# A change to a kernel

A Trainium2 kernel in Tile. Each change is traced through the code before it is run; then its result is given, and at the end why.

## The inputs

The reference program's inputs, by name, type and shape:

~~~text
L0_attn_resid: float32 [4, 512, 512]
L0_attn_Wq: float32 [512, 512]
L0_attn_Wk: float32 [512, 128]
L0_attn_Wv: float32 [512, 128]
L0_attn_Wo: float32 [512, 512]
L0_ffn_W_gate: float32 [1376, 512]
L0_ffn_W_up: float32 [1376, 512]
L0_ffn_W_down: float32 [512, 1376]
~~~

## The kernel

This version passes the check below.

~~~python
import math
from collections import deque
from contextlib import ExitStack
import numpy as np
import concourse.bass as bass
import concourse.tile as tile
from concourse import mybir
from concourse.bass import ts
from concourse.masks import make_identity
from concourse._compat import with_exitstack
F32 = mybir.dt.float32
AF = mybir.ActivationFunctionType
ALU = mybir.AluOpType
PSUM = bass.MemoryType.PSUM
B, T, D = 4, 512, 512
NH, NKV, DH = 32, 8, 16
FF = 1376
P = 128
NT = T // P
NK = D // P
NF = (FF + P - 1) // P
EPS = 1e-5
MASKED = -1e30
BIG = 3.0e38
HEAD_ROWS = np.array(
    [
        (4 * (4 * t + r) + 2 * u + hf) * DH + d
        for t in range(2)
        for u in range(2)
        for r in range(4)
        for hf in range(2)
        for d in range(DH)
    ]
)
KEY_ROWS = np.array([(4 * t + r) * DH + d for r in range(4) for t in range(2) for d in range(DH)])
ROTATE = [16 * hf + (d + 8) % 16 for hf in range(2) for d in range(DH)]
SWAP = [(d + 16) % 32 for d in range(32)]
GROUPS = [(b, m, hf) for b in range(B) for m in range(4) for hf in range(2)]
def rope_table():
    f = np.float32
    idx = np.arange(0, DH, 2, dtype=f) / f(DH)
    freq = f(1.0 / (2.0 * math.pi)) * np.power(f(500000.0), -idx)
    factor, lo, hi, length = f(32.0), f(1.0), f(4.0), f(1024.0)
    scaled = np.where(freq < lo / length, freq / factor, freq)
    smooth = np.clip((length * freq - lo) / (hi - lo), f(0.0), f(1.0))
    mixed = (f(1.0) - smooth) * (freq / factor) + smooth * freq
    freq = np.where((freq >= lo / length) & (freq <= hi / length), mixed, scaled).astype(f)
    phase = f(2.0 * math.pi) * np.arange(T, dtype=f)[None, :] * freq[:, None]
    cos, sin = np.cos(phase), np.sin(phase)
    row = np.arange(P)
    d = row % DH
    sign = np.where(d < DH // 2, -1.0, 1.0).astype(f)[:, None]
    first = (row % 32 < DH).astype(f)[:, None]
    ones = [(row % 32 == at).astype(f)[:, None] for at in (16, 0)]
    return np.concatenate([cos[d % 8], sin[d % 8] * sign, first, f(1.0) - first, *ones], axis=1).astype(f)
@with_exitstack
def preln_block_kernel(
    ctx: ExitStack,
    tc: tile.TileContext,
    x: bass.AP,
    wq: bass.AP,
    wk: bass.AP,
    wv: bass.AP,
    wo: bass.AP,
    wg: bass.AP,
    wu: bass.AP,
    wd: bass.AP,
    rope: bass.AP,
    out: bass.AP,
):
    nc = tc.nc
    const = ctx.enter_context(tc.tile_pool(name="const", bufs=1))
    work = ctx.enter_context(tc.tile_pool(name="work", bufs=1))
    small = ctx.enter_context(tc.tile_pool(name="small", bufs=4))
    ps_sc = ctx.enter_context(tc.tile_pool(name="ps_sc", bufs=1, space=PSUM))
    ps_av = ctx.enter_context(tc.tile_pool(name="ps_av", bufs=1, space=PSUM))
    ps_mm = ctx.enter_context(tc.tile_pool(name="ps_mm", bufs=3, space=PSUM))
    dram = ctx.enter_context(tc.tile_pool(name="dram", bufs=1, space=bass.MemoryType.DRAM))
    ctx.enter_context(tc.manual_schedule())
    ident = const.tile([P, P], F32, name="ident")
    make_identity(nc, ident)
    neghalf = const.tile([P, 1], F32, name="neghalf")
    nc.gpsimd.memset(neghalf, -0.5)
    mask = const.tile([P, T], F32, name="mask")
    nc.gpsimd.memset(mask, 0.0)
    nc.gpsimd.affine_select(
        out=mask[:, T - P :],
        in_=mask[:, T - P :],
        compare_op=ALU.is_ge,
        fill=MASKED,
        base=0,
        pattern=[[-1, P]],
        channel_multiplier=1,
    )
    shared = const.tile([P, 3, 2, NK, P], F32, name="shared")
    flat = shared.rearrange("p a b k m -> p (a b k m)")
    wq_sb = flat[:, : NK * D].rearrange("p (k m) -> p k m", k=NK)
    wk_sb, wv_sb = shared[:, 2, 0, :, :], shared[:, 2, 1, :, :]
    wo_sb = const.tile([P, NK, D], F32, name="wo_sb")
    wd_sb = const.tile([P, NF, D], F32, name="wd_sb")
    rope_sb = const.tile([P, 2 * T + 4], F32, name="rope_sb")
    cos, sin = rope_sb[:, 0:T], rope_sb[:, T : 2 * T]
    first, second, one16, one0 = (rope_sb[:, 2 * T + n : 2 * T + n + 1] for n in range(4))
    halves = (first, second)
    low = [const.tile([P, 32], F32, name=f"low{n}") for n in range(3)]
    lowest = [dram.tile([P, 32], F32, name=f"lowest{n}") for n in range(2)]
    homes = [const.tile([P, NF, T], F32, name=f"home{n}") for n in range(3)] + [wd_sb]
    spill = dram.tile([P, NF, T], F32, name="spill")
    def values(n):
        return homes[n][:, 8:11, :].rearrange("p a c -> p (a c)").rearrange("p (j g d) -> p j g d", j=NT, g=NKV)
    cx = [const.tile([P, T], F32, name=f"cx{m}") for m in range(4)]
    e0 = const.tile([P, 4, T], F32, name="e0")
    e1 = const.tile([P, 4, T], F32, name="e1")
    e2 = const.tile([P, 4, 2 * P], F32, name="e2")
    xnTs = {"": const.tile([P, NK, T], F32, name="xnT")}
    xnTs[1] = homes[3][:, :NK, :]
    def xnT_of(b):
        return xnTs.get(b, xnTs[""])
    pairs = [ps_sc.tile([P, 2, T], F32, name=f"sc{n}") for n in range(2)]
    plain, less = pairs
    av = ps_av.tile([P, T], F32, name="av")
    def load_w(t, src):
        nc.sync.dma_start(out=t, in_=src.rearrange("(k p) m -> p k m", p=P))
    full = deque()
    thin = [True]
    def bank():
        while len(full) > 1:
            full.popleft()[1]()
        return ps_mm.tile([P, T], F32, tag="mm", name="mm")
    xr = {}
    def load_xr(b, i):
        t = work.tile([P, D], F32, tag="xr", name="xr", bufs=6)
        nc.sync.dma_start(out=t, in_=x[b, ts(i, P), :])
        xr[b, i] = t
    def statistics(src):
        st = small.tile([P, 6], F32, tag="st", name="st")
        mv = small.tile([P, 2], F32, tag="mv", name="mv")
        rstd = small.tile([P, 1], F32, tag="rstd", name="rstd")
        nc.vector.bn_stats(st, src)
        nc.vector.bn_aggr(mv, st)
        nc.vector.tensor_scalar(rstd, mv[:, 1:2], EPS, None, ALU.add)
        nc.gpsimd.tensor_tensor(rstd, rstd, neghalf, ALU.pow)
        return src, mv, rstd
    def normalised(dst, found):
        src, mv, rstd = found
        nc.vector.tensor_scalar(dst, src, mv[:, 0:1], rstd, ALU.subtract, ALU.mult)
    aside, later, later_act = deque(), deque(), deque()
    def do(queue, n=1):
        for _ in range(min(n, len(queue))):
            queue.popleft()[1]()
    def odd_steps(us, banks=True):
        while us > 0.4:
            others = (unread and later) or aside or later
            queue = (full or others) if banks else (others or full)
            if not queue:
                return
            us -= queue[0][0]
            do(queue)
    def transposed(xn, i, xnT):
        pt = bank()
        for k in range(NK):
            nc.tensor.transpose(pt[:, ts(k, P)], xn[:, ts(k, P)], ident)
        src = pt.rearrange("p (k q) -> p k q", k=NK)
        if i % 2 and not thin[0]:
            nc.vector.tensor_copy(xnT[:, :, ts(i, P)], src)
        else:
            nc.scalar.copy(xnT[:, :, ts(i, P)], src)
    def portions(products, finish, n=2, us=0.0):
        made = {}
        def part(a):
            if a == 0:
                made["ps"] = bank()
            for step in products[len(products) * a // n : len(products) * (a + 1) // n]:
                step(made["ps"])
            if a == n - 1:
                if thin[0]:
                    full.append((us, lambda: finish(made["ps"])))
                else:
                    finish(made["ps"])
        return [lambda a=a: part(a) for a in range(n)]
    def projected(w, m, xnT, finish):
        def product(ps, k):
            nc.tensor.matmul(ps, lhsT=w[:, k, ts(m, P)], rhs=xnT[:, k, :], start=k == 0, stop=k == NK - 1)
        steps = [lambda ps, k=k: product(ps, k) for k in range(NK)]
        return [(0.86, step) for step in portions(steps, finish, 4, 1.42)]
    def rotated(ps, dst, engine=nc.gpsimd):
        rot = work.tile([P, T], F32, tag="rot", name="rot", bufs=4)
        nc.vector.stream_shuffle(rot, ps, ROTATE)
        engine.tensor_tensor(rot, rot, sin, ALU.mult)
        nc.vector.tensor_tensor(dst, ps, cos, ALU.mult)
        engine.tensor_tensor(dst, dst, rot, ALU.add)
    def both_steps(measure, norm, tiles=range(NT)):
        for i in tiles:
            yield 1.05, lambda i=i: measure(i)
            if i > 0:
                yield 0.6, lambda i=i: norm(i - 1)
            if i == NT - 1:
                yield 0.6, lambda i=i: norm(i)
    def projections(b, n, early=False):
        home, xa, found, xn = homes[n], {}, {}, {}
        xnT = xnT_of(b)
        def load(i):
            if early:
                xa[i] = xr[b, i]
            else:
                xa[i] = work.tile([P, D], F32, tag="xa", name="xa", bufs=4)
                nc.sync.dma_start(out=xa[i], in_=x[b, ts(i, P), :])
        def measure(i):
            found[i] = statistics(xa[i])
        def norm(i):
            xn[i] = work.tile([P, D], F32, tag="xa", name="xa", bufs=4) if early else xa[i]
            normalised(xn[i], found[i])
        def keys():
            def finish(ps):
                kr = work.tile([P, T], F32, tag="rot", name="kr", bufs=4)
                rotated(ps, kr, nc.vector if early else nc.gpsimd)
                def spread():
                    ks = work.tile([P, T], F32, tag="rot", name="ks", bufs=4)
                    nc.vector.stream_shuffle(ks, kr, SWAP)
                    for t, hf, src in ((0, 0, kr), (1, 1, kr), (0, 1, ks), (1, 0, ks)):
                        nc.gpsimd.tensor_scalar(
                            home[:, 4 + 2 * t + hf, :], src, halves[hf], (one16, one0)[hf], ALU.mult, ALU.add
                        )
                if early:
                    spread()
                else:
                    aside.appendleft((0.75, spread))
            return projected(wk_sb, 0, xnT, finish)
        def vals():
            def product(ps, i, k):
                nc.tensor.matmul(
                    ps[:, ts(i, P)],
                    lhsT=xnT[:, k, ts(i, P)],
                    rhs=wv_sb[:, k, :],
                    start=k == 0,
                    stop=k == NK - 1,
                )
            def finish(ps):
                nc.scalar.copy(
                    values(n)[:, :, :, DH : 2 * DH].rearrange("p i g d -> p (i g) d"),
                    ps.rearrange("p (a d) -> p a d", d=DH),
                )
            steps = [lambda ps, i=i, k=k: product(ps, i, k) for i in range(NT) for k in range(NK)]
            return [(0.9, step) for step in portions(steps, finish, 4)]
        def queries(m):
            engine = nc.vector if early and m == 0 else nc.gpsimd
            return projected(wq_sb, m, xnT, lambda ps: rotated(ps, home[:, m, :], engine))
        def begin():
            for i in range(NT):
                load(i)
            aside.extend(both_steps(measure, norm))
        def tail(i):
            while i not in xn:
                do(aside)
            transposed(xn[i], i, xnT)
        turned = [(0.45, lambda i=i: tail(i)) for i in range(NT)]
        rest = [*keys(), *queries(0), *vals()]
        for m in range(1, 4):
            rest += queries(m)
        return (0.0, begin), turned, rest
    def attended(b):
        found, xn = {}, {}
        def measure(i):
            found[i] = statistics(xr[b, i])
        def norm(i):
            xn[i] = work.tile([P, D], F32, tag="xa", name="xn", bufs=4)
            normalised(xn[i], found[i])
        def outp(i):
            def product(ps, m):
                do(later, len(later))
                nc.tensor.matmul(ps, lhsT=cx[m][:, ts(i, P)], rhs=wo_sb[:, m, :], start=m == 0, stop=m == 3)
            def finish(ps):
                nc.vector.tensor_tensor(xr[b, i], ps, xr[b, i], ALU.add)
                aside.extend(both_steps(measure, norm, [i]))
            return [(1.72, step) for step in portions([lambda ps, m=m: product(ps, m) for m in range(4)], finish)]
        def tail(i):
            while i not in xn:
                do(aside)
            transposed(xn[i], i, xnTs[""])
        def begin():
            if (b, 0) not in xr:
                for i in range(NT):
                    load_xr(b, i)
        first = [(0.0, begin), *(step for i in range(NT) for step in outp(i))]
        return first, [(0.45, lambda i=i: tail(i)) for i in range(NT)]
    wgu = {}
    def load_f(c):
        if c >= B * NF or c in wgu:
            return
        f = c % NF
        n = min(P, FF - f * P)
        t = shared[:, c % 3, :, :, :]
        for a, w in enumerate((wg, wu)):
            load_w(t[:, a, :, :n], w[:, f * P : f * P + n])
        wgu[c] = t
    def hidden(b, n):
        gs = {}
        def half(f, a):
            c = b * NF + f
            m = min(P, FF - f * P)
            def product(ps, k):
                if a == 0 and k == 0:
                    load_f(c + 2)
                nc.tensor.matmul(
                    ps[:m, :], lhsT=wgu[c][:, a, k, :m], rhs=xnTs[""][:, k, :], start=k == 0, stop=k == NK - 1
                )
            def finish(ps):
                if a == 0:
                    gs[f] = work.tile([P, T], F32, tag="g", name="g", bufs=2)
                    nc.scalar.activation(gs[f][:m, :], ps[:m, :], AF.Tanh, scale=0.5)
                    nc.vector.scalar_tensor_tensor(gs[f][:m, :], gs[f][:m, :], 1.0, ps[:m, :], ALU.add, ALU.mult)
                else:
                    nc.vector.tensor_tensor(homes[n][:m, f, :], ps[:m, :], gs[f][:m, :], ALU.mult)
            return [(1.72, step) for step in portions([lambda ps, k=k: product(ps, k) for k in range(NK)], finish)]
        return [step for f in range(NF) for a in range(2) for step in half(f, a)]
    def down(b, n, tiles=range(NT)):
        py = {}
        def part(i, lo, hi):
            if lo == 0:
                py[i] = bank()
            for f in range(lo, hi):
                m = min(P, FF - f * P)
                nc.tensor.matmul(
                    py[i], lhsT=homes[n][:m, f, ts(i, P)], rhs=wd_sb[:m, f, :], start=f == 0, stop=f == NF - 1
                )
            if hi == NF:
                nc.vector.scalar_tensor_tensor(xr[b, i], py[i], 0.5, xr[b, i], ALU.mult, ALU.add)
                nc.sync.dma_start(out=out[b, ts(i, P), :], in_=xr[b, i])
        for i in tiles:
            for lo, hi in ((0, 2), (2, 4), (4, 6), (6, 8), (8, NF)):
                yield 0.858 * (hi - lo), lambda i=i, lo=lo, hi=hi: part(i, lo, hi)
    qa = {}
    def masked(g):
        if g >= len(GROUPS):
            return
        b, m, hf = GROUPS[g]
        qa[g] = work.tile([P, T], F32, tag="qa", name="qa", bufs=3)
        nc.gpsimd.tensor_scalar(qa[g], homes[HOME[b]][:, m, :], halves[hf], 1.0, ALU.mult, ALU.mult)
    def keys_of(g):
        b, m, hf = GROUPS[g]
        return homes[HOME[b]][:, 4 + 2 * (m // 2) + hf, :]
    def rows_of(r):
        return slice(32 * r, 32 * r + 32)
    def plain_score(g, r, i, dst):
        k = keys_of(g)[rows_of(r), : P * (i + 1)]
        nc.tensor.matmul(dst, lhsT=qa[g][rows_of(r), ts(i, P)], rhs=k, start=True, stop=True)
    def less_score(g, r, j, dst):
        k = keys_of(g)[rows_of(r), ts(j, P)]
        nc.tensor.matmul(dst, lhsT=k, rhs=qa[g][rows_of(r), P * j :], start=True, stop=True)
    def both_scores(h, g, visit):
        for c, i, j, heads in visit:
            for r in heads:
                if h < len(GROUPS):
                    plain_score(h, r, i, plain[:, r % 2, c : c + P * (i + 1)])
                else:
                    less_score(g, r, j, plain[:, r % 2, c : c + T - P * j])
            for r in (2, 3) if heads[0] == 0 else (0, 1):
                less_score(g, r, j, less[:, r % 2, c : c + T - P * j])
    def greatest(g, r, i, src):
        n = P * (i + 1)
        junk = work.tile([P, T], F32, tag="junk", name="junk")
        nc.vector.tensor_tensor_reduce(
            out=junk[:, :n],
            in0=src,
            in1=mask[:, T - n :],
            scale=-1.0,
            scalar=BIG,
            op0=ALU.add,
            op1=ALU.min,
            accum_out=low[g % 3][:, NT * r + i : NT * r + i + 1],
        )
    def all_greatest(h, visit):
        if h < len(GROUPS):
            for c, i, j, heads in visit:
                for r in heads:
                    greatest(h, r, i, plain[:, r % 2, c : c + P * (i + 1)])
    def last_visit(h, g):
        for r in range(4):
            less_score(g, r, 2, pairs[r // 2][:, r % 2, : 2 * P])
        for r in range(4):
            if h < len(GROUPS):
                plain_score(h, r, 1, pairs[r // 2][:, r % 2, 2 * P :])
        for n in (0, 1):
            heads = slice(2 * n, 2 * n + 2)
            exponentials(e2[:, heads, :], pairs[n][:, :, : 2 * P])
            causal(e2, 0, heads)
        masked(g + 3)
        if h < len(GROUPS):
            for r in range(4):
                greatest(h, r, 1, pairs[r // 2][:, r % 2, 2 * P :])
    def turned_round(g):
        if g >= len(GROUPS):
            return
        t = small.tile([P, 32], F32, tag="turned", name="turned", bufs=2)
        nc.vector.transpose(t, low[g % 3])
        nc.sync.dma_start(out=lowest[g % 2], in_=t)
    def laid_out(g):
        if g >= len(GROUPS):
            return
        rows = qa[g].rearrange("(r s) (i a q) -> r s i a q", r=4, i=NT, a=4)[:, 16 * (1 - GROUPS[g][2])]
        src = lowest[g % 2].rearrange("(a u r i) q -> u i r a q", a=4, u=2, r=4)[0]
        for i in range(NT):
            nc.sync.dma_start(out=rows[:, i], in_=src[i])
    def exponentials(dst, src):
        nc.scalar.activation(dst, src, AF.Exp, scale=1.0 / math.sqrt(DH))
    def causal(e, c, heads=slice(0, 4)):
        nc.gpsimd.affine_select(
            out=e[:, heads, c : c + P],
            in_=e[:, heads, c : c + P],
            compare_op=ALU.is_ge,
            fill=0.0,
            base=0,
            pattern=[[0, heads.stop - heads.start], [1, P]],
            channel_multiplier=-1,
        )
    us = {}
    unread = []
    def averages(g):
        b, m, hf = GROUPS[g]
        v = values(HOME[b])
        while unread:
            do(later)
        for j, e, c in ((0, e0, 0), (1, e1, 0), (3, e1, 3 * P), (2, e2, 0)):
            n = T - P * j
            for r in range(4):
                nc.tensor.matmul(
                    av[32 * r : 32 * r + 32, P * j :],
                    lhsT=v[:, j, 4 * (m // 2) + r, DH * (1 - hf) : DH * (3 - hf)],
                    rhs=e[:, r, c : c + n],
                    start=j == 0,
                    stop=j == 2,
                )
        def low_half():
            us[m] = work.tile([P, T], F32, tag="us", name="us", bufs=2)
            nc.scalar.mul(cx[m], av, first)
            nc.scalar.mul(us[m], av, second)
        def high_half():
            nc.vector.scalar_tensor_tensor(cx[m], av, second, cx[m], ALU.mult, ALU.add)
        def high_sums():
            unread.clear()
            nc.vector.scalar_tensor_tensor(us[m], av, first, us[m], ALU.mult, ALU.add)
        def inverse():
            us[m, "r"] = work.tile([P, T], F32, tag="inv", name="inv", bufs=2)
            nc.vector.stream_shuffle(us[m, "r"], us[m], SWAP)
        def reciprocal(n):
            r = us[m, "r"]
            nc.vector.reciprocal(r[:, ts(n, P)], r[:, ts(n, P)])
            if n % 2:
                at = ts(n // 2, 2 * P)
                nc.gpsimd.tensor_tensor(cx[m][:, at], cx[m][:, at], r[:, at], ALU.mult)
        if hf == 0:
            later_act.append((0.0, low_half))
        else:
            unread.append(m)
            later.extend(((0.75, high_half), (0.75, high_sums), (0.75, inverse)))
            later.extend((0.9, lambda n=n: reciprocal(n)) for n in range(4))
    HOME = {0: 0, 1: 1, 2: 2, 3: 1}
    def load_columns(t, src, lo, hi):
        nc.sync.dma_start(out=t[:, :, lo:hi], in_=src[:, lo:hi].rearrange("(k p) m -> p k m", p=P))
    for i in range(NT):
        load_xr(0, i)
    load_w(wk_sb, wk)
    nc.sync.dma_start(out=rope_sb, in_=rope)
    load_columns(wq_sb, wq, 0, P)
    (begin1, turned1, rest1), (begin2, turned2, rest2), (begin3, turned3, rest3) = (
        projections(b, b) for b in range(1, B)
    )
    begin, turned, start = projections(0, 0, early=True)
    begin[1]()
    do(aside, len(aside))
    begin1[1]()
    load_w(wv_sb, wv)
    load_columns(wq_sb, wq, P, D)
    load_w(wo_sb, wo)
    for t in low:
        nc.gpsimd.memset(t, 0.0)
    nc.gpsimd.memset(values(0), 1.0)
    thin[0] = False
    for cost, step in turned:
        step()
    for cost, step in start[:2]:
        step()
    do(aside, len(aside))
    for cost, step in start[2:8]:
        step()
    masked(0)
    masked(1)
    for n in range(1, 4):
        nc.gpsimd.memset(values(n), 1.0)
    for cost, step in start[8:12]:
        step()
    low_heads, high_heads = (0, 1), (2, 3)
    visits = (
        ((0, 3, 0, low_heads),),
        ((0, 3, 0, high_heads),),
        ((0, 2, 1, low_heads), (3 * P, 0, 3, low_heads)),
        ((0, 2, 1, high_heads), (3 * P, 0, 3, high_heads)),
    )
    def fill(steps, upto, done):
        while steps and done + steps[0][0] / 2 <= upto:
            cost, step = steps.popleft()
            step()
            done += cost
            if not thin[0]:
                do(aside, 2)
        return done
    thin[0] = True
    opening = deque([*start[12:], *turned1, *rest1[:8]])
    each = sum(cost for cost, _ in opening) / 6
    done = 0.0
    for h in range(2):
        for n, entries in enumerate((((0, 3),), ((0, 2), (3 * P, 0)), ((0, 1),))):
            for c, i in entries:
                for r in range(4):
                    plain_score(h, r, i, pairs[r // 2][:, r % 2, c : c + P * (i + 1)])
            for r in range(4):
                for c, i in entries:
                    greatest(h, r, i, pairs[r // 2][:, r % 2, c : c + P * (i + 1)])
            if n == 2:
                turned_round(h)
            odd_steps((1.5, 1.0, 2.7)[n])
            done = fill(opening, each * (3 * h + n + 1), done)
        if h == 0:
            laid_out(0)
            masked(2)
    for cost, step in opening:
        step()
    def slot(b, steps):
        steps = deque(steps)
        total = sum(cost for cost, _ in steps)
        done, part = 0.0, 0.0
        groups = range(8 * b, 8 * b + 8)
        thin[0] = b == 0
        def gap():
            nonlocal done, part
            part += total / 32
            done = fill(steps, part, done)
        for g in groups:
            h = g + 2
            if g % 8 == 7:
                do(aside, len(aside))
            laid_out(g + 1)
            for n, visit in enumerate(visits):
                e = (e0, e0, e1, e1)[n]
                if h < len(GROUPS):
                    both_scores(h, g, visit)
                    exponentials(e[:, slice(0, 2) if n % 2 else slice(2, 4), :], less)
                elif n % 2 == 0:
                    both_scores(h, g, visit)
                    exponentials(e[:, 2:4, :], less)
                    exponentials(e[:, 0:2, :], plain)
                if n == 1:
                    causal(e0, 0)
                if n == 3:
                    causal(e1, 0)
                    causal(e1, 3 * P)
                all_greatest(h, visit)
                if n == 2:
                    do(later_act)
                odd_steps((1.9, 1.9, 1.7, 1.7)[n], n < 3)
                gap()
            last_visit(h, g)
            turned_round(h)
            averages(g)
            odd_steps(1.4)
        thin[0] = False
        do(full, len(full))
        for cost, step in steps:
            step()
    def after(step):
        return 0.0, step
    def woven(before, others, behind):
        return [before[0], *others[:4], *before[1:], *others[4:-1], *behind, others[-1]]
    def spilled():
        nc.scalar.dma_start(out=spill, in_=homes[3])
    def load_down():
        whole = FF // P
        load_w(wd_sb[:, :whole, :], wd[: whole * P, :])
        nc.sync.dma_start(out=wd_sb[: FF - whole * P, whole, :], in_=wd[whole * P :, :])
    def restored():
        nc.scalar.dma_start(out=homes[1], in_=spill)
    slot(0, [begin2, *rest1[8:], *turned2, begin3, *rest2, *turned3, *rest3[:-12]])
    before, behind = attended(0)
    tiles = list(down(0, 0))
    cut = len(tiles) // 2
    firsts = after(lambda: (load_f(0), load_f(1)))
    layer = hidden(0, 0)
    slot(
        1,
        [
            before[0],
            *rest3[-12:-4],
            *before[1:],
            *rest3[-4:],
            firsts,
            *behind,
            *layer[:4],
            after(spilled),
            *layer[4:20],
            after(load_down),
            *layer[20:],
            *tiles[:cut],
        ],
    )
    before, behind = attended(1)
    tiles, others = list(down(1, 0)), tiles[cut:]
    slot(2, [after(restored), *woven(before, others, behind), *hidden(1, 0), *tiles[:cut]])
    before, behind = attended(2)
    tiles, others = list(down(2, 2)), tiles[cut:]
    slot(3, [*woven(before, others, behind), *hidden(2, 2), *tiles[:cut]])
    before, behind = attended(3)
    for cost, step in [*woven(before, tiles[cut:], behind), *hidden(3, 0), *down(3, 0)]:
        step()
        do(aside, 2)
def kernel(**inputs):
    import concourse.bacc as _bacc
    from concourse.bass_utils import run_bass_kernel_spmd as _run
    a = {name: np.asarray(v) for name, v in inputs.items()}
    arrays = {
        "x": a["L0_attn_resid"],
        "wq": a["L0_attn_Wq"][:, HEAD_ROWS],
        "wk": a["L0_attn_Wk"][:, KEY_ROWS],
        "wv": a["L0_attn_Wv"],
        "wo": a["L0_attn_Wo"][HEAD_ROWS, :],
        "wg": a["L0_ffn_W_gate"].T,
        "wu": a["L0_ffn_W_up"].T,
        "wd": a["L0_ffn_W_down"].T,
        "rope": rope_table(),
    }
    nc = _bacc.Bacc("TRN2", target_bir_lowering=False, num_devices=1)
    sent, args = {}, []
    for name, v in arrays.items():
        v = np.ascontiguousarray(v)
        sent[f"in_{name}"] = v
        args.append(nc.dram_tensor(f"in_{name}", v.shape, mybir.dt.from_np(v.dtype), kind="ExternalInput").ap())
    args.append(nc.dram_tensor("out_0", (B, T, D), F32, kind="ExternalOutput").ap())
    with tile.TileContext(nc) as tc:
        preln_block_kernel(tc, *args)
    r = _run(nc, [sent], core_ids=[0])
    return r.results[0]["out_0"]
~~~

## The check

Each version is built for the chip and then run in the instruction-level simulator with its race detector on. The run must end, and the outputs must be finite and agree with the reference within bounds. A version can fail by a data race, a semaphore race, a deadlock, NaN or inf, wrong values, a read of memory that it has not written, or a refusal by the build. The simulator fills memory that was never written with NaN and refuses most reads of bytes that still belong to an earlier tile. Tile gives a tile its slot at its first write; tiles of one tag take their slots in the order in which the code first writes them, while other ready work may be reordered; a deadlock over slots is found when the kernel is built. The race detector takes semaphore waits and drains, with what follows from them, as order. Queue order serves between TensorE's matmuls and transposes, except in the row-tile case below; on another engine it does not order a compute instruction's write after an earlier compute instruction's read, whatever the distance. It also counts as data races, when nothing orders them, two engines on one PSUM bank and 32-partition quadrant, reads included; two matmuls from different row tiles of one tiling mode into one bank and quadrant; and two Pool instructions in which different Q7 cores both read or both write the same 16 partitions, the cores being counted from each operand's start partition. A wait on an engine's compute instruction covers its earlier compute instructions. Most reads of SBUF or PSUM bytes last written under another tensor's name are refused, padding included.

## Change 1, to the kernel above

~~~diff
--- before.py
+++ after.py
@@ -112,10 +112,9 @@
     e0 = const.tile([P, 4, T], F32, name="e0")
     e1 = const.tile([P, 4, T], F32, name="e1")
     e2 = const.tile([P, 4, 2 * P], F32, name="e2")
-    xnTs = {"": const.tile([P, NK, T], F32, name="xnT")}
-    xnTs[1] = homes[3][:, :NK, :]
-    def xnT_of(b):
-        return xnTs.get(b, xnTs[""])
+    xnTs = [const.tile([P, NK, T], F32, name=f"xnT{n}") for n in range(2)]
+    xnT_of = {0: xnTs[0], 1: homes[3][:, :NK, :], 2: xnTs[0], 3: xnTs[1]}
+    flip = [dram.tile([D, T], F32, name=f"flip{n}") for n in range(2)]
     pairs = [ps_sc.tile([P, 2, T], F32, name=f"sc{n}") for n in range(2)]
     plain, less = pairs
     av = ps_av.tile([P, T], F32, name="av")
@@ -145,10 +144,17 @@
         src, mv, rstd = found
         nc.vector.tensor_scalar(dst, src, mv[:, 0:1], rstd, ALU.subtract, ALU.mult)
     aside, later, later_act = deque(), deque(), deque()
+    soon = deque()
     def do(queue, n=1):
         for _ in range(min(n, len(queue))):
             queue.popleft()[1]()
     def odd_steps(us, banks=True):
+        for n in range(len(soon)):
+            left, step = soon.popleft()
+            if left > 0:
+                soon.append((left - 1, step))
+            else:
+                aside.appendleft(step)
         while us > 0.4:
             others = (unread and later) or aside or later
             queue = (full or others) if banks else (others or full)
@@ -165,6 +171,15 @@
             nc.vector.tensor_copy(xnT[:, :, ts(i, P)], src)
         else:
             nc.scalar.copy(xnT[:, :, ts(i, P)], src)
+    def flipped(xn, i, n, dst):
+        t = work.tile([P, D], F32, tag="g", name="xt", bufs=2)
+        nc.vector.transpose(t, xn)
+        turned = flip[n].rearrange("(c d) (i r s) -> i r d c s", d=32, r=4, s=32)
+        for r in range(4):
+            rows = t[32 * r : 32 * r + 32, :]
+            nc.sync.dma_start(out=turned[i, r], in_=rows.rearrange("d (c s) -> d c s", s=32))
+        for a in [i - 1, i] if i == NT - 1 else [i - 1] if i > 0 else []:
+            nc.sync.dma_start(out=dst[:, :, ts(a, P)], in_=flip[n].rearrange("(k p) t -> p k t", p=P)[:, :, ts(a, P)])
     def portions(products, finish, n=2, us=0.0):
         made = {}
         def part(a):
@@ -189,16 +204,16 @@
         engine.tensor_tensor(rot, rot, sin, ALU.mult)
         nc.vector.tensor_tensor(dst, ps, cos, ALU.mult)
         engine.tensor_tensor(dst, dst, rot, ALU.add)
-    def both_steps(measure, norm, tiles=range(NT)):
+    def both_steps(measure, norm, tiles=range(NT), cost=1.2):
         for i in tiles:
             yield 1.05, lambda i=i: measure(i)
             if i > 0:
-                yield 0.6, lambda i=i: norm(i - 1)
+                yield cost, lambda i=i: norm(i - 1)
             if i == NT - 1:
-                yield 0.6, lambda i=i: norm(i)
+                yield cost, lambda i=i: norm(i)
     def projections(b, n, early=False):
         home, xa, found, xn = homes[n], {}, {}, {}
-        xnT = xnT_of(b)
+        xnT = xnT_of[b]
         def load(i):
             if early:
                 xa[i] = xr[b, i]
@@ -210,6 +225,8 @@
         def norm(i):
             xn[i] = work.tile([P, D], F32, tag="xa", name="xa", bufs=4) if early else xa[i]
             normalised(xn[i], found[i])
+            if b > 1:
+                flipped(xn[i], i, b % 2, xnT)
         def keys():
             def finish(ps):
                 kr = work.tile([P, T], F32, tag="rot", name="kr", bufs=4)
@@ -224,7 +241,7 @@
                 if early:
                     spread()
                 else:
-                    aside.appendleft((0.75, spread))
+                    soon.append((1, (0.75, spread)))
             return projected(wk_sb, 0, xnT, finish)
         def vals():
             def product(ps, i, k):
@@ -248,12 +265,13 @@
         def begin():
             for i in range(NT):
                 load(i)
-            aside.extend(both_steps(measure, norm))
+            aside.extend(both_steps(measure, norm, cost=1.2 if b > 1 else 0.6))
         def tail(i):
             while i not in xn:
                 do(aside)
-            transposed(xn[i], i, xnT)
-        turned = [(0.45, lambda i=i: tail(i)) for i in range(NT)]
+            if b < 2:
+                transposed(xn[i], i, xnT)
+        turned = [(0.45 if b < 2 else 0.0, lambda i=i: tail(i)) for i in range(NT)]
         rest = [*keys(), *queries(0), *vals()]
         for m in range(1, 4):
             rest += queries(m)
@@ -265,6 +283,7 @@
         def norm(i):
             xn[i] = work.tile([P, D], F32, tag="xa", name="xn", bufs=4)
             normalised(xn[i], found[i])
+            flipped(xn[i], i, b % 2, xnTs[0])
         def outp(i):
             def product(ps, m):
                 do(later, len(later))
@@ -273,16 +292,15 @@
                 nc.vector.tensor_tensor(xr[b, i], ps, xr[b, i], ALU.add)
                 aside.extend(both_steps(measure, norm, [i]))
             return [(1.72, step) for step in portions([lambda ps, m=m: product(ps, m) for m in range(4)], finish)]
-        def tail(i):
-            while i not in xn:
+        def tail():
+            while NT - 1 not in xn:
                 do(aside)
-            transposed(xn[i], i, xnTs[""])
         def begin():
             if (b, 0) not in xr:
                 for i in range(NT):
                     load_xr(b, i)
         first = [(0.0, begin), *(step for i in range(NT) for step in outp(i))]
-        return first, [(0.45, lambda i=i: tail(i)) for i in range(NT)]
+        return first, [(0.0, tail)]
     wgu = {}
     def load_f(c):
         if c >= B * NF or c in wgu:
@@ -302,7 +320,7 @@
                 if a == 0 and k == 0:
                     load_f(c + 2)
                 nc.tensor.matmul(
-                    ps[:m, :], lhsT=wgu[c][:, a, k, :m], rhs=xnTs[""][:, k, :], start=k == 0, stop=k == NK - 1
+                    ps[:m, :], lhsT=wgu[c][:, a, k, :m], rhs=xnTs[0][:, k, :], start=k == 0, stop=k == NK - 1
                 )
             def finish(ps):
                 if a == 0:
@@ -538,6 +556,8 @@
         for g in groups:
             h = g + 2
             if g % 8 == 7:
+                aside.extend(step for _, step in soon)
+                soon.clear()
                 do(aside, len(aside))
             laid_out(g + 1)
             for n, visit in enumerate(visits):
@@ -579,7 +599,7 @@
         nc.sync.dma_start(out=wd_sb[: FF - whole * P, whole, :], in_=wd[whole * P :, :])
     def restored():
         nc.scalar.dma_start(out=homes[1], in_=spill)
-    slot(0, [begin2, *rest1[8:], *turned2, begin3, *rest2, *turned3, *rest3[:-12]])
+    slot(0, [begin2, *rest1[8:], *turned2, begin3, *rest2, *turned3, *rest3[:-16]])
     before, behind = attended(0)
     tiles = list(down(0, 0))
     cut = len(tiles) // 2
@@ -589,11 +609,12 @@
         1,
         [
             before[0],
-            *rest3[-12:-4],
+            *rest3[-16:-8],
             *before[1:],
-            *rest3[-4:],
             firsts,
+            *rest3[-8:-1],
             *behind,
+            rest3[-1],
             *layer[:4],
             after(spilled),
             *layer[4:20],
@@ -607,6 +628,7 @@
     slot(2, [after(restored), *woven(before, others, behind), *hidden(1, 0), *tiles[:cut]])
     before, behind = attended(2)
     tiles, others = list(down(2, 2)), tiles[cut:]
+    cut -= 4
     slot(3, [*woven(before, others, behind), *hidden(2, 2), *tiles[:cut]])
     before, behind = attended(3)
     for cost, step in [*woven(before, tiles[cut:], behind), *hidden(3, 0), *down(3, 0)]:
~~~

### Trace

1. The diff in order:
 - `xnTs` becomes two const tiles of [128,4,512] F32. `xnT_of` becomes a dict, and b=2 uses `xnTs[0]`, b=3 `xnTs[1]`. DRAM `flip0` and `flip1` are [512,512].
 - `soon` holds delayed key `spread` steps, moved to `aside` in `odd_steps`.
 - `flipped`: a vector transpose into tag "g", four DMAs to `flip[n]`, and DMAs back to `dst`.
 - `both_steps` costs change. `norm` calls `flipped` for b>1 and in `attended`. The tails for b>1 and in `attended` lose their PE transposes.
 - `hidden` reads `xnTs[0]`. `slot` flushes `soon` at g%8==7.
 - Slot 0 takes `rest3[:-16]`. Slot 1 is rewoven, with `firsts` ahead of `rest3[-8:-1]`. `cut -= 4` comes before slot 3.

2. Space, in bytes per partition.
 - Const: ident 512, neghalf 32, mask 2048, shared 12288, wo 8192, wd 22528, rope 4128, low 384, homes 67584, cx 8192, e0 to e2 20480, xnT 16384. Total 162752.
 - Work: xr 12288, rot 8192, xa 8192, g 4096, qa 6144, junk 2048, us 4096, inv 4096. Total 49152.
 - Small: st, mv and rstd 384, turned 256. Total 640.
 - The sum is 212544 against about 212,800. It fits by less than 300 bytes, a thin margin. PSUM stays at 4+1+3 = 8 banks.

3. Does `flipped` place the data correctly? The Trainium skill's VectorE page describes the transpose as a grid of independent 32×32 blocks. So t[32r+d, 32c+s] = xn[32r+s, 32c+d]. The write view `turned[i, r]` sends this to flip[32c+d, 128i+32r+s], which is feature by token. Tile i=0 copies nothing back, i=1 copies column block 0, i=2 copies block 1, and i=3 copies blocks 2 and 3. Each block has had all four r writes, 16 c by 32 d by 32 s, before its read. Each run is 32×4 = 128 bytes and contiguous. The later partition dim is never stepped on the SBUF side. The layout is right and every byte is written.

4. Are the DRAM reads ordered after the writes? `flip` is a pool tile, as `lowest` is, and Tile places a wait for each overlap. WAR on `flip[0]` (b=2, then attended 0, then attended 2) is handled in the same way.

5. Is `xnTs[0]` overwritten early? Batch 0's readers are in `start`, whose end is in `opening`, before slot 0's `begin2`. Batch 2's readers, `rest2`, all lie in slot 0. Attended(0) flips only in slot 1. Batch 3 has its own `xnTs[1]`. `hidden` starts after `behind`, whose tail runs until xn[3] exists, and norm(3) issues the last copies in the same step. This is sound.

6. Tag "g": an `xt` is read by four DMAs issued right behind it. The `gs[f]` tiles appear only inside `hidden`, with all norms of that batch done. Two slots suffice.

7. `soon`: an entry (1, step) is requeued once at the next `odd_steps` and reaches `aside` at the second. Batch 1's keys come from `opening`, and its first scores are at h=8, g=6 of slot 0, many calls later. The flush at g=7, 15 and so on precedes the next batch's later use. `kr` holds one of four rot slots meanwhile, leaving three. No fault here.

8. Slot 1. `rest3` has 4 keys + 4 queries(0) + 4 vals + 12 = 24 steps. `rest3[:-16]` is keys and queries(0). `rest3[-16:-8]` is vals and queries(1). `rest3[-8:]` is queries(2) and queries(3). Each queries step reads `w[:, k, ts(m, P)]` with w = `wq_sb`. Is `wq_sb` intact at that point? `wq_sb = flat[:, : NK * D]` is the first 2048 elements of `shared`, and one third of `shared` is 2·4·128 = 1024 elements. So `wq_sb` is exactly `shared[:, 0]` and `shared[:, 1]`.

9. `firsts` is `load_f(0), load_f(1)`. For c=0, t = `shared[:, 0]`, n=128, so elements 0..1023 (k=0,1 of wq) receive gate and up columns 0..127. For c=1, t = `shared[:, 1]`, so elements 1024..2047 (k=2,3) receive columns 128..255. `after(...)` gives a step of cost 0.0, run in list order. The old list had `rest3[-4:]` before `firsts`. The new one has `firsts, *rest3[-8:-1], *behind, rest3[-1]`. No line reloads wq.

10. Tile therefore makes queries(2) and queries(3) of batch 3 wait for those loads, and their eight steps multiply by FFN weights. No race arises, since the trace order is kept. The bytes belong to the same tensor `shared` and are finite, so no read is refused. The results go to `homes[3][:, 2]` and `homes[3][:, 3]`, then to `spill`, then to `homes[1]`, and become the queries of m=2 and m=3, half of batch 3's heads. The row maximum is computed from these same scores, so the softmax stays finite but has the wrong weights.

11. The wk and wv third is safe: vals of batch 3 precede `firsts`, and `load_f(2)` runs in `layer[0]`, after `rest3[-1]`.

12. `cut -= 4` makes cut 6. Slot 3 runs down(2) tile 0 and one part of tile 1, and the final list starts with `before[0]`, which loads xr[3,0..3]. Live then are xr[2,1], xr[2,2] and xr[2,3], so 3+4 = 7 tiles meet `bufs=6`. Formerly it was 2+4 = 6. The load of xr[3,3] needs xr[2,1] released, and that tile's output DMA is written later on the same sync queue. Is this a cycle? If `manual_schedule` pins each queue to code order, it is one. By the check's statement other ready work may be reordered past a write that lacks a slot, and the matmuls and output DMA of tile 1 do not need xr[3,3], so the release can come. Whether `manual_schedule` pins each queue to code order is not shown here, so this stays a real possibility and not a certainty.

13. Weighing: the overwritten `wq_sb` is certain on every schedule and alters batch 3's attention. The seven xr tiles may stop the build first if sync order is fixed. The space sum fits, narrowly. The forecast is finite wrong values, with a slot deadlock as the main alternative.

Verdict before the run: it gives wrong values (chance of passing: 4 in 100).

### Result

The version deadlocked.

~~~text
DeadlockException: Deadlock detected!
Tile xr_5048 (needed by I-5049, InstDMACopy from kernel.py::132) is waiting for a slot of tag 'xr' (without tag= or offset=, a tile's tag is its name) of pool 'work' (bufs=6); all of that tag's slots are held by xr_4003, xr_4005, xr_4007, xr_5042, xr_5044, xr_5046.
If the tiles on a line above must be live at the same time, raise bufs= for their tag or give some of them another tag.
  line 659, in kernel: with tile.TileContext(nc) as tc:
~~~

## Trying a fix

Step 12 found it: holders xr_4003, xr_4005 and xr_4007 are xr[2,1] to xr[2,3]; xr_5042, xr_5044 and xr_5046 are xr[3,0] to xr[3,2]; xr_5048 is xr[3,3], against bufs=6. Loading must follow tile 1's end. Steps 8 to 10's overwritten `wq_sb` is mended too.

~~~diff
--- before.py
+++ after.py
@@ -591,5 +591,5 @@
         return 0.0, step
     def woven(before, others, behind):
-        return [before[0], *others[:4], *before[1:], *others[4:-1], *behind, others[-1]]
+        return [*others[:4], before[0], *before[1:], *others[4:-1], *behind, others[-1]]
     def spilled():
         nc.scalar.dma_start(out=spill, in_=homes[3])
@@ -612,8 +612,8 @@
             *rest3[-16:-8],
             *before[1:],
-            firsts,
             *rest3[-8:-1],
             *behind,
             rest3[-1],
+            firsts,
             *layer[:4],
             after(spilled),
~~~

After the reordering, `others[:4]` closes down(2) tile 1 and writes its output before batch 3 loads, so 2+4 tiles meet six slots; slots 2 and 3 also peak at 2+4. `firsts` now follows every read of `wq_sb` and precedes `layer`. No space is added and `cut -= 4` stays. The main risk is a fault in the `flip` copies or the delayed `spread` that the build error hid. Chance of passing: 85 in 100.

The patched version passed the check.

The run confirms that the patched version passes the check; it was not run on a chip. It does not test either hunk alone, so the `firsts` hunk rests on the code. The patch cures the deadlock for the check. "Loading must follow tile 1's end" holds only for xr[3,3]. Given up are earlier `xr` loads, also in slots 2 and 3, and the earlier place of `load_f(0)` and `load_f(1)`, which was wrong, since the last queries still read the bytes that they overwrite. By the same count, reordering only the last list would end the deadlock; that was not run.

## Why change 1 failed

The rule comes from the check: slots are given at the first write, and tiles of one tag are first written in code order. A load whose slot is freed only by a DMA written behind it, on the same `nc.sync` queue, got none here. Before the change, `cut` at 10 had finished tiles 0 and 1 before the last list, so 2 + 4 = 6 tiles met `bufs=6`.

On a chip. The build stops while the instructions are being ordered, so no program exists and nothing reaches a chip.

The trace in hindsight. Step 12 found the cause with correct counts, then weakened it: "the matmuls and output DMA of tile 1 do not need xr[3,3], so the release can come". That leaned on the check's remark that other ready work may be reordered. The code prints `ctx.enter_context(tc.manual_schedule())`, whose lines are left out, and both DMAs are on `nc.sync`, with the freeing one second. Seven tiles against `bufs=6`, with the release written behind the seventh load, should have led the ranking.

Step 13 ranked the wrong values first as certain on every schedule, although a build stop comes before any value exists. The wrong values of steps 8 to 10 follow from the code, but no run showed them. The patched version lacks that fault: `firsts` comes after `rest3[-1]`, the last read of `wq_sb`.

To carry over. When a change moves the point where work is split between two lists, recount the live tiles of each tag at the next bulk load against `bufs`. If a needed slot's freeing DMA is written after that load on the same queue under `manual_schedule()`, do not count on reordering to save it.
